# A change to a kernel

A Trainium2 kernel in raw Bass. Each change is traced through the code before it is run; then its result is given, and at the end why.

## The inputs

From the reference program:

~~~python
kernel_name = 'mk_dlrm_tower_d1_rec_r8_17b2c2'
~~~

The reference program's inputs, by name, type and shape:

~~~text
dense_ctx: float32 [2048, 16]
ids: int32 [2048, 32]
tbl_0: float32 [1000, 64]
tbl_1: float32 [125000, 64]
tbl_2: float32 [12500, 64]
tbl_3: float32 [1250, 64]
tbl_4: float32 [12500, 64]
tbl_5: float32 [125000, 64]
tbl_6: float32 [1000, 64]
tbl_7: float32 [12500, 64]
tbl_8: float32 [125000, 64]
tbl_9: float32 [1000, 64]
tbl_10: float32 [1000, 64]
tbl_11: float32 [1250, 64]
tbl_12: float32 [12500, 64]
tbl_13: float32 [12500, 64]
tbl_14: float32 [1250, 64]
tbl_15: float32 [1000, 64]
tbl_16: float32 [1250, 64]
tbl_17: float32 [12500, 64]
tbl_18: float32 [1250, 64]
tbl_19: float32 [12500, 64]
tbl_20: float32 [1000, 64]
tbl_21: float32 [1000, 64]
tbl_22: float32 [1000, 64]
tbl_23: float32 [12500, 64]
tbl_24: float32 [1250, 64]
tbl_25: float32 [1250, 64]
tbl_26: float32 [1250, 64]
tbl_27: float32 [1000, 64]
tbl_28: float32 [1250, 64]
tbl_29: float32 [1000, 64]
tbl_30: float32 [1000, 64]
tbl_31: float32 [1000, 64]
W_top1: float32 [512, 512]
b_top1: float32 [512]
W_top2: float32 [512, 256]
b_top2: float32 [256]
W_top3: float32 [256, 1]
L0_rec_kernel: float32 [64, 496, 64]
~~~

## The kernel

This version passes the check below.

~~~python
from contextlib import ExitStack
import concourse.bass as bass
from concourse import mybir
ALU = mybir.AluOpType
ACT = mybir.ActivationFunctionType
AX_X = mybir.AxisListType.X
F32 = mybir.dt.float32
I32 = mybir.dt.int32
U32 = mybir.dt.uint32
P = 128
BANK = 512
GF = 8
GS = GF // 2
T_RING = 3
SHARED_RING = 4
PAIRS = 128
EVERY = 4
CHUNKS = {4: range(0, 16), 8: range(16, 32), 12: range(32, 48), 16: range(48, 64)}
LAST_CHUNKS = {3: range(0, 64)}
EVAC_AFTER = 2
PAUSE_AFTER = 4
TR_STEP = (-4, 2, 10, 20)
Z_STEP = 6
MLP_STEP = {("l1", 0): (1, 17), ("l1", 1): (1, 21), ("l1", 2): (1, 24), ("l1", 3): (1, 29),
            ("l2", 0): (2, 16), ("l2", 1): (2, 21), ("l3", 0): (2, 25)}
BEFORE_LAST_STEP = MLP_STEP | {("l2", 0): (2, 0), ("l2", 1): (2, 4), ("l3", 0): (2, 8)}
LAST_STEP = {("l1", 0): 17, ("l1", 1): 19, ("l1", 2): 21, ("l1", 3): 23, ("l2", 0): 25, ("l2", 1): 27, ("l3", 0): 30}
def plan(fields):
    slots = []
    for h in range(fields // GF):
        for g in range(h):
            for a in range(GS * g, GS * g + GS):
                right = range(GF * h, GF * h + GF)
                slots.append((("cross", g, h, a), [[(2 * a + x, j) for j in right] for x in (0, 1)]))
        f = [GF * h + x for x in range(GF)]
        slots.append((("first", h, h, None),
                      [[(f[x], j) for j in f[2:8]] + [(f[4 + x], j) for j in f[6:8]] for x in (0, 1)]))
        slots.append((("second", h, h, None),
                      [[(f[2], j) for j in f[4:8]] + [(f[0], f[1]), (f[4], f[5])],
                       [(f[3], j) for j in f[4:8]] + [(f[3], f[2]), (f[7], f[6])]]))
    return slots
def runs(pairs):
    out = []
    for m, (i, _) in enumerate(pairs):
        if out and out[-1][0] == i:
            out[-1][2] += 1
        else:
            out.append([i, m, 1])
    return out
def z_columns(size, dense):
    at, columns = 0, {}
    for s in range(len(size)):
        if s % EVERY:
            columns[s] = at
            at += size[s]
    at += dense
    for s in range(0, len(size), EVERY):
        columns[s] = at
        at += size[s]
    return columns
def dlrm_tower(nc, dense, ids, tables, W1, b1, W2, b2, W3, KT, out):
    B, DC = dense.shape
    NF = len(tables)
    D = tables[0].shape[1]
    H1, H2 = W2.shape
    TILES = B // P
    NP = NF * (NF - 1) // 2
    GROUPS = NF // GF
    KC = W1.shape[0] // P
    M1, M2 = H1 // P, H2 // P
    SLOTS = plan(NF)
    NS = len(SLOTS)
    SIZE = [len(halves[0]) + len(halves[1]) for _, halves in SLOTS]
    K_AT = [sum(SIZE[:s]) for s in range(NS)]
    Z_AT = z_columns(SIZE, DC)
    DENSE_AT = (KC - 1) * P - DC
    assert Z_AT[0] == (KC - 1) * P and sum(SIZE[::EVERY]) == PAIRS and all(x == 2 * GF for x in SIZE[::EVERY])
    assert sum(SIZE) == NP and NP + DC == KC * P and 2 * D == P and TILES % 2 == 0
    STEPS = TILES * NS
    first_left = [min(s for s, (k, _) in enumerate(SLOTS) if k[1] == g) for g in range(GROUPS)]
    first_right = [min(s for s, (k, _) in enumerate(SLOTS) if k[2] == g) for g in range(GROUPS)]
    last_right = [max(s for s, (k, _) in enumerate(SLOTS) if k[2] == g) for g in range(GROUPS)]
    MLPS = [(2 * x, 2 * x + 1) for x in range(TILES // 2 - 1)] + [(TILES - 2,), (TILES - 1,)]
    SHARED = [(t, s) for t in range(TILES) for s in range(NS) if s % EVERY]
    shared_at = {x: n for n, x in enumerate(SHARED)}
    shared_tile = len(SHARED) // TILES
    batch_end = [NS * t + NS - EVERY for t in range(TILES)]
    chunk_at = {end + lag: (t, hs) for t, end in enumerate(batch_end)
                for lag, hs in (LAST_CHUNKS if t == TILES - 1 else CHUNKS).items()}
    evac_at = {end + max(CHUNKS) + EVAC_AFTER: t for t, end in enumerate(batch_end)}
    uses = []
    for t in range(TILES):
        for g in range(GROUPS):
            uses.append((max(-1, NS * t + TR_STEP[g]), "tr", t, g))
        if t < TILES - 1:
            uses.append((NS * (t + 1) + Z_STEP, "z", t, 0))
    for x, tiles in enumerate(MLPS[:-1]):
        steps = LAST_STEP if len(tiles) == 1 else BEFORE_LAST_STEP if len(MLPS[x + 1]) == 1 else MLP_STEP
        for (what, m), at in steps.items():
            at = NS * (tiles[-1] + at[0]) + at[1] if len(tiles) == 2 else NS * (TILES - 1) + at
            uses.append((at, what, x, m))
    uses.sort(key=lambda x: x[0])
    ordinal = {use[1:]: n for n, use in enumerate(uses)}
    uses_at = {}
    for n, (at, *use) in enumerate(uses):
        uses_at.setdefault(at, []).append((n, *use))
    ctx = ExitStack()
    with ctx:
        def sb(name, shape, dt):
            return ctx.enter_context(nc.sbuf_tensor(name, shape, dt))
        def sem(name):
            return ctx.enter_context(nc.semaphore(name))
        kst = sb("kst", [P, NP * D // 2], F32)
        E = sb("E", [P, 2, NF, D], F32)
        eT = sb("eT", [P, NF // 2, P], F32)
        prod = sb("prod", [P, SHARED_RING, 2 * BANK], F32)
        prod_b = sb("prod_b", [P, 2, D, PAIRS], F32)
        z = sb("z", [P, 2, KC * P], F32)
        zT = sb("zT", [P, KC, 2 * P], F32)
        h1T = sb("h1T", [P, M1, 2 * P], F32)
        h2T = sb("h2T", [P, M2, 2 * P], F32)
        w1 = sb("w1", [P, KC, H1], F32)
        w2 = sb("w2", [P, M1, H2], F32)
        w3 = sb("w3", [P, M2], F32)
        b1c = sb("b1c", [P, M1], F32)
        b2c = sb("b2c", [P, M2], F32)
        ident = sb("ident", [P, P], F32)
        idx = sb("idx", [P, TILES, NF], I32)
        y = sb("y", [1, B], F32)
        pause = sb("pause", [P, BANK], F32)
        T = ctx.enter_context(nc.psum_tensor("T", [P, T_RING, 2 * BANK], F32))
        psE = ctx.enter_context(nc.psum_tensor("psE", [P, BANK], F32))
        psZ = ctx.enter_context(nc.psum_tensor("psZ", [P, BANK], F32))
        idx_first = sem("idx_first")
        idx_rest = sem("idx_rest")
        gathered = [[sem(f"gathered{u}_{g}") for g in range(GROUPS)] for u in range(2)]
        dense_in = [sem(f"dense_in{u}") for u in range(2)]
        weights_in = sem("weights_in")
        k_in = [sem(f"k_in{s}") for s in range(NS)]
        ident_0 = sem("ident_0")
        ident_1 = sem("ident_1")
        paused = sem("paused")
        bank_full = sem("bank_full")
        bank_free = sem("bank_free")
        t_ready = sem("t_ready")
        mult_done = sem("mult_done")
        dve_reduced = sem("dve_reduced")
        act_reduced = sem("act_reduced")
        summed = sem("summed")
        z_block_out = sem("z_block_out")
        tail_pe = sem("tail_pe")
        tail_act = sem("tail_act")
        y_out = sem("y_out")
        def share(s):
            return {16: 7 if s % 8 == 2 else 8, 12: 5}[SIZE[s]]
        def k_cols(s):
            return slice(K_AT[s] * D // 2, (K_AT[s] + SIZE[s]) * D // 2)
        def place(t, s):
            return prod[:, shared_at[t, s] % SHARED_RING, :]
        def by_pair(t, s):
            if s % EVERY:
                return place(t, s)[:, 0:SIZE[s] * D].rearrange("p (x m h) -> p x m h", x=2, h=D)
            at = s // EVERY * 2 * GF
            return prod_b[:, t % 2, :, at:at + 2 * GF].rearrange("p h (x m) -> p x m h", x=2)
        def s_ring(t, s):
            return (NS * t + s) % T_RING
        block = ctx.enter_context(nc.Block())
        @block.sync
        def _(sp):
            def load_k(s):
                sp.dma_start(kst[:, k_cols(s)], KT[:, k_cols(s)]).then_inc(k_in[s], 16)
            def load_dense(t):
                sp.dma_start(z[:, t % 2, DENSE_AT:DENSE_AT + DC], dense[bass.ts(t, P), :]).then_inc(dense_in[t % 2], 16)
            def store_y(x):
                start, size = MLPS[x][0] * P, len(MLPS[x]) * P
                sp.dma_start(out[:, start:start + size], y[:, start:start + size]).then_inc(y_out, 16)
            sp.dma_start(idx[:, 0, :], ids[0:P, :]).then_inc(idx_first, 16)
            for s in range(first_right[1]):
                load_k(s)
            for g in range(1, GROUPS):
                sp.wait_ge(gathered[0][g - 1], 16 * GF)
                for s in range(first_right[g], last_right[g] + 1):
                    load_k(s)
                if g == 1:
                    sp.dma_start(idx[:, 1:TILES, :], ids[P:B, :].rearrange("(t p) f -> p t f", p=P)).then_inc(idx_rest, 16)
            load_dense(0)
            load_dense(1)
            sp.dma_start(w1[:, :, :], W1.rearrange("(k p) m -> p k m", p=P)).then_inc(weights_in, 16)
            sp.dma_start(w2[:, :, :], W2.rearrange("(k p) m -> p k m", p=P)).then_inc(weights_in, 16)
            sp.dma_start(w3[:, :], W3).then_inc(weights_in, 16)
            sp.dma_start(b1c[:, :], b1).then_inc(weights_in, 16)
            sp.dma_start(b2c[:, :], b2).then_inc(weights_in, 16)
            for t in range(TILES):
                if t >= 1 and t + 1 < TILES:
                    sp.wait_ge(bank_full, ordinal["z", t - 1, 0] + 1)
                    load_dense(t + 1)
                for x, tiles in enumerate(MLPS[:-1]):
                    if ordinal["l3", x, 0] < ordinal.get(("z", t, 0), len(uses)) and (
                            t == 0 or ordinal["l3", x, 0] >= ordinal["z", t - 1, 0]):
                        sp.wait_ge(bank_free, ordinal["l3", x, 0] + 1)
                        store_y(x)
            sp.wait_ge(tail_act, 2 + M1 + M2)
            store_y(len(MLPS) - 1)
            sp.wait_ge(y_out, 16 * len(MLPS))
        @block.gpsimd
        def _(pool):
            def gather(t, f):
                u, g = t % 2, f // GF
                if t == 0 and f == 0:
                    pool.wait_ge(idx_first, 16)
                if t == 1 and f == 0:
                    pool.wait_ge(idx_rest, 16)
                if t >= 1 and NS * (t - 1) + f > 0:
                    pool.wait_ge(mult_done, NS * (t - 1) + f)
                nc.gpsimd.indirect_dma_start(
                    out=E[:, u, f, :], out_offset=None, in_=tables[f],
                    in_offset=bass.IndirectOffsetOnAxis(ap=idx[:, t, f:f + 1].bitcast(U32), axis=0),
                ).then_inc(gathered[u][g], 16)
            def keep_apart(n):
                if n > 0:
                    pool.wait_ge(paused, n)
                nc.gpsimd.memset(pause[:, :], 0.0).then_inc(paused, 1)
            nc.gpsimd.memset(ident[:, :], 0.0).then_inc(ident_0, 1)
            for f in range(GF):
                gather(0, f)
                if f % PAUSE_AFTER == PAUSE_AFTER - 1:
                    keep_apart(f // PAUSE_AFTER)
            pool.wait_ge(ident_0, 1)
            nc.gpsimd.affine_select(out=ident[:, :], in_=ident[:, :], compare_op=ALU.not_equal, fill=1.0,
                                    base=0, pattern=[[-1, P]], channel_multiplier=1).then_inc(ident_1, 1)
            for f in range(GF, NF):
                gather(0, f)
                if f % PAUSE_AFTER == PAUSE_AFTER - 1:
                    keep_apart(f // PAUSE_AFTER)
            for t in range(1, TILES):
                for f in range(NF):
                    gather(t, f)
        @block.scalar
        def _(act):
            def evacuate(n, what, x, m):
                act.wait_ge(bank_full, n + 1)
                if what == "tr":
                    last = nc.scalar.activation(eT[:, GS * m:GS * m + GS, :], psE[:, :].rearrange("p (a b) -> p a b", b=P), ACT.Copy)
                elif what == "z":
                    at = x % 2 * P if x < TILES - 2 else 0
                    last = nc.scalar.activation(zT[:, 0:KC - 1, at:at + P], psE[:, 0:(KC - 1) * P].rearrange("p (k b) -> p k b", b=P), ACT.Copy)
                else:
                    size = len(MLPS[x]) * P
                    if what == "l1":
                        last = nc.scalar.activation(h1T[:, m, 0:size], psE[:, 0:size], ACT.Relu, bias=b1c[:, m:m + 1])
                    elif what == "l2":
                        last = nc.scalar.activation(h2T[:, m, 0:size], psE[:, 0:size], ACT.Relu, bias=b2c[:, m:m + 1])
                    else:
                        last = nc.scalar.activation(y[:, MLPS[x][0] * P:MLPS[x][0] * P + size], psE[0:1, 0:size], ACT.Copy)
                last.then_inc(bank_free, 1)
            def evacuate_block(t):
                at = t % 2 * P if t < TILES - 2 else 0
                act.wait_ge(summed, t + 1)
                nc.scalar.activation(zT[:, KC - 1, at:at + P], psZ[:, 0:P], ACT.Copy).then_inc(z_block_out, 1)
            def reduce(t, s):
                act.wait_ge(mult_done, NS * t + s + 1)
                if s == 1 and t >= 2:
                    act.wait_ge(bank_full, ordinal["z", t - 2, 0] + 1)
                for m in range(share(s), SIZE[s]):
                    x = place(t, s)[:, m * D:(m + 1) * D]
                    last = nc.scalar.activation(x, x, ACT.Copy, accum_out=z[:, t % 2, Z_AT[s] + m:Z_AT[s] + m + 1])
                last.then_inc(act_reduced, 1)
            for n, *use in uses_at.get(-1, []):
                evacuate(n, *use)
            first_layer = True
            for t in range(TILES):
                for s in range(NS):
                    if NS * t + s in evac_at:
                        evacuate_block(evac_at[NS * t + s])
                    for n, what, x, m in uses_at.get(NS * t + s + 1, []):
                        if what == "l1" and first_layer:
                            act.wait_ge(weights_in, 5 * 16)
                            first_layer = False
                        evacuate(n, what, x, m)
                    if NS * t + s == 0:
                        for n, *use in uses_at.get(0, []):
                            evacuate(n, *use)
                    if (t, s) in shared_at:
                        reduce(t, s)
            act.wait_ge(tail_pe, 1)
            nc.scalar.activation(zT[:, 0:KC - 1, 0:P], psE[:, 0:(KC - 1) * P].rearrange("p (k b) -> p k b", b=P), ACT.Copy).then_inc(tail_act, 1)
            evacuate_block(TILES - 1)
            for m in range(M1):
                act.wait_ge(tail_pe, 2 + m)
                nc.scalar.activation(h1T[:, m, 0:P], T[:, m // 2, m % 2 * BANK:m % 2 * BANK + P], ACT.Relu,
                                     bias=b1c[:, m:m + 1]).then_inc(tail_act, 1)
            for m in range(M2):
                act.wait_ge(tail_pe, 2 + M1 + m)
                nc.scalar.activation(h2T[:, m, 0:P], T[:, 2, m * BANK:m * BANK + P], ACT.Relu,
                                     bias=b2c[:, m:m + 1]).then_inc(tail_act, 1)
            act.wait_ge(tail_pe, 2 + M1 + M2)
            nc.scalar.activation(y[:, B - P:B], psE[0:1, 0:P], ACT.Copy).then_inc(tail_act, 1)
        @block.vector
        def _(dve):
            def multiply(t, s):
                (kind, g, h, _), _ = SLOTS[s]
                u = t % 2
                if s == first_right[h]:
                    dve.wait_ge(gathered[u][h], 16 * GF * (t // 2 + 1))
                dve.wait_ge(t_ready, NS * t + s + 1)
                if s % EVERY:
                    before = shared_at[t, s] - SHARED_RING + 1
                    if before > 0:
                        dve.wait_ge(act_reduced, before)
                        dve.wait_ge(dve_reduced, before)
                elif s == 0 and t >= 2:
                    dve.wait_ge(summed, t - 1)
                p = by_pair(t, s)
                ts = T[:, s_ring(t, s), :].rearrange("p (x m h) -> p x m h", x=2, h=D)
                right = E[:, u, GF * h:GF * h + GF, :]
                def twice(a, c):
                    return right[:, a:c, :].unsqueeze(1).broadcast_to([P, 2, c - a, D])
                if kind == "cross":
                    last = nc.vector.tensor_tensor(p, ts, twice(0, GF), ALU.mult)
                elif kind == "first":
                    nc.vector.tensor_tensor(p[:, :, 0:6, :], ts[:, :, 0:6, :], twice(2, 8), ALU.mult)
                    last = nc.vector.tensor_tensor(p[:, :, 6:8, :], ts[:, :, 6:8, :], twice(6, 8), ALU.mult)
                else:
                    nc.vector.tensor_tensor(p[:, :, 0:4, :], ts[:, :, 0:4, :], twice(4, 8), ALU.mult)
                    last = nc.vector.tensor_tensor(p[:, :, 4:6, :], ts[:, :, 4:6, :],
                                                   right.rearrange("p (k f) h -> p f k h", k=2)[:, 1:3, :, :], ALU.mult)
                last.then_inc(mult_done, 1)
            def reduce(t, s):
                k = share(s)
                dve.wait_ge(mult_done, NS * t + s + 1)
                nc.vector.tensor_reduce(z[:, t % 2, Z_AT[s]:Z_AT[s] + k], place(t, s)[:, 0:k * D].rearrange("p (n h) -> p n h", h=D),
                                        AX_X, ALU.add).then_inc(dve_reduced, 1)
            for at in range(STEPS + 1):
                t, s = at // NS, at % NS
                if at < STEPS:
                    multiply(t, s)
                    if s == 0 and t >= 2:
                        dve.wait_ge(bank_full, ordinal["z", t - 2, 0] + 1)
                if at >= 1 and ((at - 1) // NS, (at - 1) % NS) in shared_at:
                    reduce((at - 1) // NS, (at - 1) % NS)
        @block.tensor
        def _(pe):
            def transpose_group(t, g):
                pe.wait_ge(gathered[t % 2][g], 16 * GF * (t // 2 + 1))
                for a in range(GS):
                    f = GF * g + 2 * a
                    last = nc.tensor.transpose(psE[:, a * P:(a + 1) * P], E[:, t % 2, f:f + 2, :].rearrange("p f h -> p (f h)"), ident[:, :])
                last.then_inc(bank_full, 1)
            def transpose_z(t):
                pe.wait_ge(dve_reduced, shared_tile * (t + 1))
                pe.wait_ge(act_reduced, shared_tile * (t + 1))
                pe.wait_ge(dense_in[t % 2], 16 * (t // 2 + 1))
                for k in range(KC - 1):
                    last = nc.tensor.transpose(psE[:, k * P:(k + 1) * P], z[:, t % 2, k * P:(k + 1) * P], ident[:, :])
                return last
            def layer(o, w, src, blocks):
                for k in range(blocks):
                    last = nc.tensor.matmul(o, w(k), src[:, k, :], start=(k == 0), stop=(k == blocks - 1))
                return last
            def dense_layer(what, m, size, o):
                if what == "l1":
                    return layer(o, lambda k: w1[:, k, m * P:(m + 1) * P], zT[:, :, 0:size], KC)
                if what == "l2":
                    return layer(o, lambda k: w2[:, k, m * P:(m + 1) * P], h1T[:, :, 0:size], M1)
                return layer(o[0:1], lambda k: w3[:, k:k + 1], h2T[:, :, 0:size], M2)
            def use_bank(n, what, x, m):
                if n > 0:
                    pe.wait_ge(bank_free, n)
                if what == "tr":
                    transpose_group(x, m)
                elif what == "z":
                    transpose_z(x).then_inc(bank_full, 1)
                else:
                    if what == "l1" and x == 0 and m == 0:
                        pe.wait_ge(weights_in, 5 * 16)
                    if what == "l1" and m == 0:
                        pe.wait_ge(z_block_out, MLPS[x][-1] + 1)
                    size = len(MLPS[x]) * P
                    dense_layer(what, m, size, psE[:, 0:size]).then_inc(bank_full, 1)
            def products(t, s):
                (kind, g, h, _), halves = SLOTS[s]
                if t == 0:
                    pe.wait_ge(k_in[s], 16)
                if s == first_left[g]:
                    pe.wait_ge(bank_free, ordinal["tr", t, g] + 1)
                if kind != "cross":
                    pe.wait_ge(bank_free, ordinal["tr", t, h] + 1)
                if NS * t + s >= T_RING:
                    pe.wait_ge(mult_done, NS * t + s - T_RING + 1)
                parts = [runs(half) for half in halves]
                order = [(x, *part) for both in zip(*parts) for x, part in enumerate(both)]
                order += [(x, *part) for x in (0, 1) for part in parts[x][min(map(len, parts)):]]
                at = K_AT[s] * D // 2
                for x, i, m, w in order:
                    rows = slice(x * D, x * D + D)
                    assert i % 2 == x
                    last = nc.tensor.matmul(T[:, s_ring(t, s), x * BANK + m * D:x * BANK + (m + w) * D],
                                            eT[rows, i // 2, :], kst[rows, at + m * D:at + (m + w) * D], start=True, stop=True)
                last.then_inc(t_ready, 1)
            def sum_chunk(n, hs):
                if hs.start == 0:
                    pe.wait_ge(mult_done, batch_end[n] + 1)
                    if n > 0:
                        pe.wait_ge(z_block_out, n)
                for h in hs:
                    last = nc.tensor.matmul(psZ[:, 0:P], prod_b[:, n % 2, h, :], ident[:, :], is_transpose=True,
                                            start=(h == 0), stop=(h == D - 1))
                if hs.stop == D:
                    last.then_inc(summed, 1)
            pe.wait_ge(ident_1, 1)
            for n, *use in uses_at.get(-1, []):
                use_bank(n, *use)
            for at in range(STEPS):
                products(at // NS, at % NS)
                for n, *use in uses_at.get(at, []):
                    use_bank(n, *use)
                if at in chunk_at:
                    sum_chunk(*chunk_at[at])
            pe.wait_ge(bank_free, len(uses))
            transpose_z(TILES - 1).then_inc(tail_pe, 1)
            pe.wait_ge(tail_act, 1)
            pe.wait_ge(z_block_out, TILES)
            for m in range(M1):
                dense_layer("l1", m, P, T[:, m // 2, m % 2 * BANK:m % 2 * BANK + P]).then_inc(tail_pe, 1)
            pe.wait_ge(tail_act, 1 + M1)
            for m in range(M2):
                dense_layer("l2", m, P, T[:, 2, m * BANK:m * BANK + P]).then_inc(tail_pe, 1)
            pe.wait_ge(tail_act, 1 + M1 + M2)
            dense_layer("l3", 0, P, psE[:, 0:P]).then_inc(tail_pe, 1)
def kernel(**inputs):
    import numpy as np
    import concourse.bacc as bacc
    from concourse.bass_utils import run_bass_kernel_spmd
    nc = bacc.Bacc("TRN2", target_bir_lowering=False, num_devices=1)
    arrays = {}
    def given(name, a):
        a = np.ascontiguousarray(a)
        arrays[name] = a
        return nc.dram_tensor(name, a.shape, mybir.dt.from_np(a.dtype), kind="ExternalInput").ap()
    fields = inputs["ids"].shape[1]
    args = [given(n, inputs[n]) for n in ("dense_ctx", "ids")]
    args.append([given(f"tbl_{f}", inputs[f"tbl_{f}"]) for f in range(fields)])
    def number(i, j):
        i, j = min(i, j), max(i, j)
        return i * (fields - 1) - i * (i - 1) // 2 + j - i - 1
    slots = plan(fields)
    W1 = np.asarray(inputs["W_top1"])
    pairs = W1.shape[0] - inputs["dense_ctx"].shape[1]
    columns = z_columns([len(halves[0]) + len(halves[1]) for _, halves in slots], W1.shape[0] - pairs)
    rows = np.full(W1.shape[0], -1)
    for s, (_, halves) in enumerate(slots):
        for m, (i, j) in enumerate(halves[0] + halves[1]):
            rows[columns[s] + m] = number(i, j)
    rows[rows < 0] = np.arange(pairs, W1.shape[0])
    args += [given("W_top1", W1[rows]), given("b_top1", np.asarray(inputs["b_top1"]).reshape(-1, P).T),
             given("W_top2", inputs["W_top2"]), given("b_top2", np.asarray(inputs["b_top2"]).reshape(-1, P).T),
             given("W_top3", np.asarray(inputs["W_top3"]).reshape(-1, P).T)]
    k = np.asarray(inputs["L0_rec_kernel"])
    rows = [np.concatenate([k[:, number(i, j), :].T if i < j else k[:, number(i, j), :]
                            for _, halves in slots for i, j in halves[x]], axis=1) for x in (0, 1)]
    args.append(given("K_T", np.concatenate(rows, axis=0)))
    batch = inputs["ids"].shape[0]
    out = nc.dram_tensor("y_out_dram", (1, batch), F32, kind="ExternalOutput").ap()
    dlrm_tower(nc, *args, out)
    r = run_bass_kernel_spmd(nc, [arrays], core_ids=[0])
    return r.results[0]["y_out_dram"].reshape(batch, 1)
~~~

## The check

Each version is built for the chip and then run in the instruction-level simulator with its race detector on. The run must end, and the outputs must be finite and agree with the reference within bounds. A version can fail by a data race, a semaphore race, a deadlock, NaN or inf, wrong values, a read of memory that it has not written, or a refusal by the build. The simulator fills memory that was never written with NaN and refuses most reads of bytes that still belong to an earlier tile.

## Change 1, to the kernel above

~~~diff
--- before.py
+++ after.py
@@ -13,31 +13,45 @@
 GS = GF // 2
 T_RING = 3
 SHARED_RING = 4
-PAIRS = 128
-EVERY = 4
-CHUNKS = {4: range(0, 16), 8: range(16, 32), 12: range(32, 48), 16: range(48, 64)}
-LAST_CHUNKS = {3: range(0, 64)}
-EVAC_AFTER = 2
+TURNED_RING = 6
+BURST = 2
+SUM_LAG = 3
+QUAD = 32
+ORDER = ("first second",
+         "turned first turned turned second turned",
+         "cross turned cross first turned cross turned second cross turned",
+         "cross turned cross turned cross turned first turned cross turned second turned turned turned")
+TURNED_BLOCKS = {1: (0,), 2: (1,), 3: (0, 1)}
+CROSS_BLOCKS = {1: (), 2: (0,), 3: (2,)}
 PAUSE_AFTER = 4
 TR_STEP = (-4, 2, 10, 20)
 Z_STEP = 6
-MLP_STEP = {("l1", 0): (1, 17), ("l1", 1): (1, 21), ("l1", 2): (1, 24), ("l1", 3): (1, 29),
-            ("l2", 0): (2, 16), ("l2", 1): (2, 21), ("l3", 0): (2, 25)}
+MLP_STEP = {("l1", 0): (1, 13), ("l1", 1): (1, 17), ("l1", 2): (1, 24), ("l1", 3): (1, 31),
+            ("l2", 0): (2, 13), ("l2", 1): (2, 17), ("l3", 0): (2, 24)}
 BEFORE_LAST_STEP = MLP_STEP | {("l2", 0): (2, 0), ("l2", 1): (2, 4), ("l3", 0): (2, 8)}
 LAST_STEP = {("l1", 0): 17, ("l1", 1): 19, ("l1", 2): 21, ("l1", 3): 23, ("l2", 0): 25, ("l2", 1): 27, ("l3", 0): 30}
 def plan(fields):
     slots = []
     for h in range(fields // GF):
-        for g in range(h):
-            for a in range(GS * g, GS * g + GS):
-                right = range(GF * h, GF * h + GF)
-                slots.append((("cross", g, h, a), [[(2 * a + x, j) for j in right] for x in (0, 1)]))
         f = [GF * h + x for x in range(GF)]
-        slots.append((("first", h, h, None),
-                      [[(f[x], j) for j in f[2:8]] + [(f[4 + x], j) for j in f[6:8]] for x in (0, 1)]))
-        slots.append((("second", h, h, None),
-                      [[(f[2], j) for j in f[4:8]] + [(f[0], f[1]), (f[4], f[5])],
-                       [(f[3], j) for j in f[4:8]] + [(f[3], f[2]), (f[7], f[6])]]))
+        cross = [(g, a) for g in CROSS_BLOCKS.get(h, ()) for a in range(GS)]
+        turned = [(g, a) for g in TURNED_BLOCKS.get(h, ()) for a in range(GS)]
+        for kind in ORDER[h].split():
+            if kind == "cross":
+                g, a = cross.pop(0)
+                slots.append(((kind, g, h, a), [[(GF * g + 2 * a + x, j) for j in f] for x in (0, 1)]))
+            elif kind == "turned":
+                g, a = turned.pop(0)
+                slots.append(((kind, g, h, a), [[(GF * g + 2 * m + x, j) for m in range(GS) for j in f[2 * a:2 * a + 2]]
+                                                for x in (0, 1)]))
+            elif kind == "first":
+                slots.append(((kind, h, h, None),
+                              [[(f[x], j) for j in f[2:8]] + [(f[4 + x], j) for j in f[6:8]] for x in (0, 1)]))
+            else:
+                slots.append(((kind, h, h, None),
+                              [[(f[2], j) for j in f[4:8]] + [(f[0], f[1]), (f[4], f[5])],
+                               [(f[3], j) for j in f[4:8]] + [(f[3], f[2]), (f[7], f[6])]]))
+        assert not cross and not turned
     return slots
 def runs(pairs):
     out = []
@@ -47,16 +61,17 @@
         else:
             out.append([i, m, 1])
     return out
-def z_columns(size, dense):
-    at, columns = 0, {}
-    for s in range(len(size)):
-        if s % EVERY:
-            columns[s] = at
-            at += size[s]
-    at += dense
-    for s in range(0, len(size), EVERY):
-        columns[s] = at
-        at += size[s]
+def z_columns(slots, dense):
+    at, k, columns = 0, 0, []
+    upright = sum(len(halves[0]) + len(halves[1]) for (kind, *_), halves in slots if kind != "turned")
+    for (kind, *_), halves in slots:
+        n = len(halves[0]) + len(halves[1])
+        if kind != "turned":
+            columns.append(list(range(at, at + n)))
+            at += n
+        else:
+            columns.append([upright + dense + q % 2 * P + q // 2 * QUAD + 2 * k + j for q in range(n // 2) for j in (0, 1)])
+            k += 1
     return columns
 def dlrm_tower(nc, dense, ids, tables, W1, b1, W2, b2, W3, KT, out):
     B, DC = dense.shape
@@ -72,22 +87,26 @@
     NS = len(SLOTS)
     SIZE = [len(halves[0]) + len(halves[1]) for _, halves in SLOTS]
     K_AT = [sum(SIZE[:s]) for s in range(NS)]
-    Z_AT = z_columns(SIZE, DC)
-    DENSE_AT = (KC - 1) * P - DC
-    assert Z_AT[0] == (KC - 1) * P and sum(SIZE[::EVERY]) == PAIRS and all(x == 2 * GF for x in SIZE[::EVERY])
+    UPRIGHT = [s for s in range(NS) if SLOTS[s][0][0] != "turned"]
+    TURNED = [s for s in range(NS) if SLOTS[s][0][0] == "turned"]
+    Z_COLUMNS = z_columns(SLOTS, DC)
+    Z_AT = {s: Z_COLUMNS[s][0] for s in UPRIGHT}
+    DENSE_AT = sum(SIZE[s] for s in UPRIGHT)
+    ZB = (DENSE_AT + DC) // P
+    assert DENSE_AT + DC == ZB * P and len(TURNED) == QUAD // 2 and KC == ZB + 2 and len(TURNED) % BURST == 0
     assert sum(SIZE) == NP and NP + DC == KC * P and 2 * D == P and TILES % 2 == 0
     STEPS = TILES * NS
     first_left = [min(s for s, (k, _) in enumerate(SLOTS) if k[1] == g) for g in range(GROUPS)]
     first_right = [min(s for s, (k, _) in enumerate(SLOTS) if k[2] == g) for g in range(GROUPS)]
+    first_upright = [min(s for s, (k, _) in enumerate(SLOTS) if k[2] == g and k[0] != "turned") for g in range(GROUPS)]
+    first_turned = {h: min(s for s, (k, _) in enumerate(SLOTS) if k[2] == h and k[0] == "turned") for h in TURNED_BLOCKS}
     last_right = [max(s for s, (k, _) in enumerate(SLOTS) if k[2] == g) for g in range(GROUPS)]
     MLPS = [(2 * x, 2 * x + 1) for x in range(TILES // 2 - 1)] + [(TILES - 2,), (TILES - 1,)]
-    SHARED = [(t, s) for t in range(TILES) for s in range(NS) if s % EVERY]
-    shared_at = {x: n for n, x in enumerate(SHARED)}
-    shared_tile = len(SHARED) // TILES
-    batch_end = [NS * t + NS - EVERY for t in range(TILES)]
-    chunk_at = {end + lag: (t, hs) for t, end in enumerate(batch_end)
-                for lag, hs in (LAST_CHUNKS if t == TILES - 1 else CHUNKS).items()}
-    evac_at = {end + max(CHUNKS) + EVAC_AFTER: t for t, end in enumerate(batch_end)}
+    upright_at = {(t, s): len(UPRIGHT) * t + n for t in range(TILES) for n, s in enumerate(UPRIGHT)}
+    turned_at = {(t, s): len(TURNED) * t + n for t in range(TILES) for n, s in enumerate(TURNED)}
+    bursts = len(TURNED) // BURST
+    burst_at = {NS * t + TURNED[BURST * n + BURST - 1] + SUM_LAG: (t, n) for t in range(TILES) for n in range(bursts)}
+    evac_at = {NS * t + TURNED[-1] + SUM_LAG: t for t in range(TILES - 1)}
     uses = []
     for t in range(TILES):
         for g in range(GROUPS):
@@ -112,10 +131,10 @@
             return ctx.enter_context(nc.semaphore(name))
         kst = sb("kst", [P, NP * D // 2], F32)
         E = sb("E", [P, 2, NF, D], F32)
-        eT = sb("eT", [P, NF // 2, P], F32)
+        eT = sb("eT", [P, 2, NF // 2, P], F32)
         prod = sb("prod", [P, SHARED_RING, 2 * BANK], F32)
-        prod_b = sb("prod_b", [P, 2, D, PAIRS], F32)
-        z = sb("z", [P, 2, KC * P], F32)
+        prod_t = sb("prod_t", [P, TURNED_RING, 2 * BANK], F32)
+        z = sb("z", [P, 2, ZB * P], F32)
         zT = sb("zT", [P, KC, 2 * P], F32)
         h1T = sb("h1T", [P, M1, 2 * P], F32)
         h2T = sb("h2T", [P, M2, 2 * P], F32)
@@ -125,6 +144,7 @@
         b1c = sb("b1c", [P, M1], F32)
         b2c = sb("b2c", [P, M2], F32)
         ident = sb("ident", [P, P], F32)
+        ones = sb("ones", [P, 2 * QUAD - 2], F32)
         idx = sb("idx", [P, TILES, NF], I32)
         y = sb("y", [1, B], F32)
         pause = sb("pause", [P, BANK], F32)
@@ -139,6 +159,8 @@
         k_in = [sem(f"k_in{s}") for s in range(NS)]
         ident_0 = sem("ident_0")
         ident_1 = sem("ident_1")
+        ones_0 = sem("ones_0")
+        ones_1 = sem("ones_1")
         paused = sem("paused")
         bank_full = sem("bank_full")
         bank_free = sem("bank_free")
@@ -152,16 +174,13 @@
         tail_act = sem("tail_act")
         y_out = sem("y_out")
         def share(s):
-            return {16: 7 if s % 8 == 2 else 8, 12: 5}[SIZE[s]]
+            return {16: 5, 12: 4}[SIZE[s]]
         def k_cols(s):
             return slice(K_AT[s] * D // 2, (K_AT[s] + SIZE[s]) * D // 2)
         def place(t, s):
-            return prod[:, shared_at[t, s] % SHARED_RING, :]
-        def by_pair(t, s):
-            if s % EVERY:
-                return place(t, s)[:, 0:SIZE[s] * D].rearrange("p (x m h) -> p x m h", x=2, h=D)
-            at = s // EVERY * 2 * GF
-            return prod_b[:, t % 2, :, at:at + 2 * GF].rearrange("p h (x m) -> p x m h", x=2)
+            return prod[:, upright_at[t, s] % SHARED_RING, :]
+        def place_turned(t, s):
+            return prod_t[:, turned_at[t, s] % TURNED_RING, :]
         def s_ring(t, s):
             return (NS * t + s) % T_RING
         block = ctx.enter_context(nc.Block())
@@ -240,10 +259,10 @@
             def evacuate(n, what, x, m):
                 act.wait_ge(bank_full, n + 1)
                 if what == "tr":
-                    last = nc.scalar.activation(eT[:, GS * m:GS * m + GS, :], psE[:, :].rearrange("p (a b) -> p a b", b=P), ACT.Copy)
+                    last = nc.scalar.activation(eT[:, x % 2, GS * m:GS * m + GS, :], psE[:, :].rearrange("p (a b) -> p a b", b=P), ACT.Copy)
                 elif what == "z":
                     at = x % 2 * P if x < TILES - 2 else 0
-                    last = nc.scalar.activation(zT[:, 0:KC - 1, at:at + P], psE[:, 0:(KC - 1) * P].rearrange("p (k b) -> p k b", b=P), ACT.Copy)
+                    last = nc.scalar.activation(zT[:, 0:ZB, at:at + P], psE[:, 0:ZB * P].rearrange("p (k b) -> p k b", b=P), ACT.Copy)
                 else:
                     size = len(MLPS[x]) * P
                     if what == "l1":
@@ -255,11 +274,11 @@
                 last.then_inc(bank_free, 1)
             def evacuate_block(t):
                 at = t % 2 * P if t < TILES - 2 else 0
-                act.wait_ge(summed, t + 1)
-                nc.scalar.activation(zT[:, KC - 1, at:at + P], psZ[:, 0:P], ACT.Copy).then_inc(z_block_out, 1)
+                act.wait_ge(summed, bursts * (t + 1))
+                nc.scalar.activation(zT[:, ZB:KC, at:at + P], psZ[:, 0:2 * P].rearrange("p (k b) -> p k b", b=P), ACT.Copy).then_inc(z_block_out, 1)
             def reduce(t, s):
                 act.wait_ge(mult_done, NS * t + s + 1)
-                if s == 1 and t >= 2:
+                if s == UPRIGHT[0] and t >= 2:
                     act.wait_ge(bank_full, ordinal["z", t - 2, 0] + 1)
                 for m in range(share(s), SIZE[s]):
                     x = place(t, s)[:, m * D:(m + 1) * D]
@@ -280,10 +299,10 @@
                     if NS * t + s == 0:
                         for n, *use in uses_at.get(0, []):
                             evacuate(n, *use)
-                    if (t, s) in shared_at:
+                    if (t, s) in upright_at:
                         reduce(t, s)
             act.wait_ge(tail_pe, 1)
-            nc.scalar.activation(zT[:, 0:KC - 1, 0:P], psE[:, 0:(KC - 1) * P].rearrange("p (k b) -> p k b", b=P), ACT.Copy).then_inc(tail_act, 1)
+            nc.scalar.activation(zT[:, 0:ZB, 0:P], psE[:, 0:ZB * P].rearrange("p (k b) -> p k b", b=P), ACT.Copy).then_inc(tail_act, 1)
             evacuate_block(TILES - 1)
             for m in range(M1):
                 act.wait_ge(tail_pe, 2 + m)
@@ -298,19 +317,27 @@
         @block.vector
         def _(dve):
             def multiply(t, s):
-                (kind, g, h, _), _ = SLOTS[s]
+                (kind, g, h, a), _ = SLOTS[s]
                 u = t % 2
-                if s == first_right[h]:
+                dve.wait_ge(t_ready, NS * t + s + 1)
+                if kind == "turned":
+                    if s == first_turned[h]:
+                        dve.wait_ge(bank_free, ordinal["tr", t, h] + 1)
+                    n = turned_at[t, s] - TURNED_RING
+                    if n >= 0:
+                        dve.wait_ge(summed, n // BURST + 1)
+                    j = (GF * h) // 2 + a
+                    nc.vector.tensor_tensor(place_turned(t, s).rearrange("p (q b) -> p q b", b=P),
+                                            T[:, s_ring(t, s), :].rearrange("p (q b) -> p q b", b=P),
+                                            eT[:, u, j:j + 1, :].broadcast_to([P, 2 * GS, P]), ALU.mult).then_inc(mult_done, 1)
+                    return
+                if s == first_upright[h]:
                     dve.wait_ge(gathered[u][h], 16 * GF * (t // 2 + 1))
-                dve.wait_ge(t_ready, NS * t + s + 1)
-                if s % EVERY:
-                    before = shared_at[t, s] - SHARED_RING + 1
-                    if before > 0:
-                        dve.wait_ge(act_reduced, before)
-                        dve.wait_ge(dve_reduced, before)
-                elif s == 0 and t >= 2:
-                    dve.wait_ge(summed, t - 1)
-                p = by_pair(t, s)
+                before = upright_at[t, s] - SHARED_RING + 1
+                if before > 0:
+                    dve.wait_ge(act_reduced, before)
+                    dve.wait_ge(dve_reduced, before)
+                p = place(t, s)[:, 0:SIZE[s] * D].rearrange("p (x m h) -> p x m h", x=2, h=D)
                 ts = T[:, s_ring(t, s), :].rearrange("p (x m h) -> p x m h", x=2, h=D)
                 right = E[:, u, GF * h:GF * h + GF, :]
                 def twice(a, c):
@@ -330,13 +357,17 @@
                 dve.wait_ge(mult_done, NS * t + s + 1)
                 nc.vector.tensor_reduce(z[:, t % 2, Z_AT[s]:Z_AT[s] + k], place(t, s)[:, 0:k * D].rearrange("p (n h) -> p n h", h=D),
                                         AX_X, ALU.add).then_inc(dve_reduced, 1)
+            nc.vector.memset(ones[:, :], 0.0).then_inc(ones_0, 1)
+            dve.wait_ge(ones_0, 1)
+            for x in (0, 1):
+                nc.vector.memset(ones[x * D:x * D + D, QUAD - 2 + x:QUAD - 1 + x], 1.0).then_inc(ones_1, 1)
             for at in range(STEPS + 1):
                 t, s = at // NS, at % NS
                 if at < STEPS:
                     multiply(t, s)
-                    if s == 0 and t >= 2:
+                    if s == UPRIGHT[0] and t >= 2:
                         dve.wait_ge(bank_full, ordinal["z", t - 2, 0] + 1)
-                if at >= 1 and ((at - 1) // NS, (at - 1) % NS) in shared_at:
+                if at >= 1 and ((at - 1) // NS, (at - 1) % NS) in upright_at:
                     reduce((at - 1) // NS, (at - 1) % NS)
         @block.tensor
         def _(pe):
@@ -347,10 +378,10 @@
                     last = nc.tensor.transpose(psE[:, a * P:(a + 1) * P], E[:, t % 2, f:f + 2, :].rearrange("p f h -> p (f h)"), ident[:, :])
                 last.then_inc(bank_full, 1)
             def transpose_z(t):
-                pe.wait_ge(dve_reduced, shared_tile * (t + 1))
-                pe.wait_ge(act_reduced, shared_tile * (t + 1))
+                pe.wait_ge(dve_reduced, len(UPRIGHT) * (t + 1))
+                pe.wait_ge(act_reduced, len(UPRIGHT) * (t + 1))
                 pe.wait_ge(dense_in[t % 2], 16 * (t // 2 + 1))
-                for k in range(KC - 1):
+                for k in range(ZB):
                     last = nc.tensor.transpose(psE[:, k * P:(k + 1) * P], z[:, t % 2, k * P:(k + 1) * P], ident[:, :])
                 return last
             def layer(o, w, src, blocks):
@@ -383,30 +414,41 @@
                     pe.wait_ge(k_in[s], 16)
                 if s == first_left[g]:
                     pe.wait_ge(bank_free, ordinal["tr", t, g] + 1)
-                if kind != "cross":
+                if kind in ("first", "second"):
                     pe.wait_ge(bank_free, ordinal["tr", t, h] + 1)
                 if NS * t + s >= T_RING:
                     pe.wait_ge(mult_done, NS * t + s - T_RING + 1)
+                at = K_AT[s] * D // 2
+                if kind == "turned":
+                    for m in range(GS):
+                        for x in (0, 1):
+                            rows = slice(x * D, x * D + D)
+                            last = nc.tensor.matmul(T[:, s_ring(t, s), x * BANK + m * P:x * BANK + (m + 1) * P],
+                                                    kst[rows, at + m * P:at + (m + 1) * P], eT[rows, t % 2, GS * g + m, :],
+                                                    start=True, stop=True)
+                    last.then_inc(t_ready, 1)
+                    return
                 parts = [runs(half) for half in halves]
                 order = [(x, *part) for both in zip(*parts) for x, part in enumerate(both)]
                 order += [(x, *part) for x in (0, 1) for part in parts[x][min(map(len, parts)):]]
-                at = K_AT[s] * D // 2
                 for x, i, m, w in order:
                     rows = slice(x * D, x * D + D)
                     assert i % 2 == x
                     last = nc.tensor.matmul(T[:, s_ring(t, s), x * BANK + m * D:x * BANK + (m + w) * D],
-                                            eT[rows, i // 2, :], kst[rows, at + m * D:at + (m + w) * D], start=True, stop=True)
+                                            eT[rows, t % 2, i // 2, :], kst[rows, at + m * D:at + (m + w) * D], start=True, stop=True)
                 last.then_inc(t_ready, 1)
-            def sum_chunk(n, hs):
-                if hs.start == 0:
-                    pe.wait_ge(mult_done, batch_end[n] + 1)
-                    if n > 0:
-                        pe.wait_ge(z_block_out, n)
-                for h in hs:
-                    last = nc.tensor.matmul(psZ[:, 0:P], prod_b[:, n % 2, h, :], ident[:, :], is_transpose=True,
-                                            start=(h == 0), stop=(h == D - 1))
-                if hs.stop == D:
-                    last.then_inc(summed, 1)
+            def sum_burst(t, n):
+                pe.wait_ge(mult_done, NS * t + TURNED[BURST * n + BURST - 1] + 1)
+                if n == 0 and t == 0:
+                    pe.wait_ge(ones_1, 2)
+                if n == 0 and t > 0:
+                    pe.wait_ge(z_block_out, t)
+                for k in range(BURST * n, BURST * n + BURST):
+                    p = place_turned(t, TURNED[k])
+                    for c in range(P // QUAD):
+                        last = nc.tensor.matmul(psZ[c * QUAD:(c + 1) * QUAD, 0:2 * P], ones[:, QUAD - 2 - 2 * k:2 * QUAD - 2 - 2 * k],
+                                                p[:, 2 * c * P:(2 * c + 2) * P], start=(k == 0), stop=(k == len(TURNED) - 1))
+                last.then_inc(summed, 1)
             pe.wait_ge(ident_1, 1)
             for n, *use in uses_at.get(-1, []):
                 use_bank(n, *use)
@@ -414,8 +456,11 @@
                 products(at // NS, at % NS)
                 for n, *use in uses_at.get(at, []):
                     use_bank(n, *use)
-                if at in chunk_at:
-                    sum_chunk(*chunk_at[at])
+                if at in burst_at:
+                    sum_burst(*burst_at[at])
+            for at in range(STEPS, STEPS + SUM_LAG):
+                if at in burst_at:
+                    sum_burst(*burst_at[at])
             pe.wait_ge(bank_free, len(uses))
             transpose_z(TILES - 1).then_inc(tail_pe, 1)
             pe.wait_ge(tail_act, 1)
@@ -446,11 +491,11 @@
     slots = plan(fields)
     W1 = np.asarray(inputs["W_top1"])
     pairs = W1.shape[0] - inputs["dense_ctx"].shape[1]
-    columns = z_columns([len(halves[0]) + len(halves[1]) for _, halves in slots], W1.shape[0] - pairs)
+    columns = z_columns(slots, W1.shape[0] - pairs)
     rows = np.full(W1.shape[0], -1)
     for s, (_, halves) in enumerate(slots):
         for m, (i, j) in enumerate(halves[0] + halves[1]):
-            rows[columns[s] + m] = number(i, j)
+            rows[columns[s][m]] = number(i, j)
     rows[rows < 0] = np.arange(pairs, W1.shape[0])
     args += [given("W_top1", W1[rows]), given("b_top1", np.asarray(inputs["b_top1"]).reshape(-1, P).T),
              given("W_top2", inputs["W_top2"]), given("b_top2", np.asarray(inputs["b_top2"]).reshape(-1, P).T),
~~~

### Trace

1. Hunks in diff order.
 - Constants: ring of 6 for turned products, bursts of 2, lag 3, new `ORDER`, moved `MLP_STEP`.
 - `plan`: slots reordered, new kind "turned". `z_columns`: now one list per slot.
 - Sizes: `UPRIGHT`, `TURNED`, `ZB`, `burst_at`, `evac_at`.
 - Buffers: `eT` doubled, `prod_b` replaced by `prod_t`, `z` narrowed, `ones` added. Semaphores `ones_0`, `ones_1`.
 - ACT: `eT[:, x % 2, ...]`, `zT[:, 0:ZB]`, `zT[:, ZB:KC]` from 256 columns of `psZ`.
 - DVE: turned multiply, `ones` memsets, moved gathered wait.
 - PE: turned products, `sum_burst`, drain loop after STEPS.
 - Host: W1 rows permuted by `columns[s][m]`.

2. Counts. The four `TR_STEP` entries imply 32 fields. `ORDER` gives 2+6+10+14 = 32 slots. Turned slots are 2,4,5,7,9,12,14,17,19,21,23,25,27,29,30,31 (16). Upright slots: 8 cross and 4 "first" of 16 pairs, 4 "second" of 12, 128+64+48 = 240. With 256 turned pairs the sum is 496 = 32·31/2. The blocks cover (h,g) = (1,0), (2,0), (2,1), (3,0), (3,1), (3,2), each once. `DENSE_AT + DC == ZB * P` holds for DC 16: ZB 2, KC 4. The asserts hold.

3. Does a turned product give the right numbers? `kst[rows, at + m*P ...]` holds pairs (m,j0),(m,j1), because halves run over m, then two j. As the stationary operand it gives 128 output rows (j,h); the moving `eT[rows, t % 2, GS*g+m, :]` is field GF*g+2m+x, the half's left field. Output column is x*512+m*128, so q = 4x+m. The multiply uses `eT[:, u, j:j+1, :]` with j = 4h+a, whose rows are fields 2a and 2a+1 of group h. The layouts match.

4. Does the reduction land in the expected rows? `ones` has ones at rows 0–63 column 30 and rows 64–127 column 31. Slice 30-2k to 62-2k puts them at local columns 2k, 2k+1; k=0 uses 30..61, k=15 uses 0..31, within 62. Quadrant c takes q = 2c, 2c+1. Result: partition 32c+2k+j, column block q%2. `z_columns` says 256 + q%2*128 + q//2*32 + 2k+j; the host enumerates x, m, j likewise. W1 rows agree; dense fills 240..255.

5. PSUM accumulation. Four groups share the psZ bank, one per quadrant, with `start=(k == 0)`. The Trainium skill's PSUM page states that on trn2 a first matmul clears the bank only over the 32-partition quadrants it writes, so the four starts do not erase each other. All 32 rows of each quadrant are written, so `psZ[:, 0:2*P]` is fully defined.

6. Operand legality. Sum matmul: stationary [128,32], moving [128,256] fp32, output at partitions 0/32/64/96, one bank. The TensorE page lists 0/32/64/96 as tile positions, the column coming from the output's start. Partition 96 is the one new position the builder could dislike; nothing printed rejects it. Turned products keep half x in bank x, so the two row tiles never share a bank. The turned multiply has one PSUM input and one SBUF input. Memsets start at partitions 0 and 64.

7. Space. `prod_b` frees 65536 B per partition and `z` 2048; `prod_t` adds 24576, `eT` 8192, `ones` 248. SBUF shrinks. PSUM stays 6+1+1 banks.

8. Is `eT` overwritten while tile t-2 still reads it? ACT evacuates only after `bank_full`, after the PE transpose, after `gathered[t % 2][g]`, whose DMAs waited for `mult_done` ≥ 32(t-1). That covers every multiply of tile t-2, hence DVE reads and, through `t_ready`, PE reads. The same wait protects `E`.

9. Does each reader wait for its `eT` write? PE: `first_left` is 0, 3, 11, 24. Turned slot 2 (g=0) follows slot 0's wait, slot 9 (g=1) follows slot 3, cross slot 18 (g=2) follows slot 11. DVE turned slots wait `bank_free, ordinal["tr", t, h] + 1` at 2, 9, 19; later ones follow in program order. Uprights wait `gathered` at `first_upright` 0, 3, 8, 18.

10. Can those DVE waits deadlock? Slot 9 needs the group-2 transpose, issued at PE step 10, after slot 9's own products. Step 10 needs `mult_done` ≥ 8, slots 0–7. ACT evacuates that use at its step 9, after `reduce(0,8)`, which needs `mult_done` 9, slots 0–8. Neither needs slot 9. Slot 19: PE step 20 needs 18, ACT needs 19; both come earlier. Slot 2: PE step 2 needs none, and ACT evacuates at s=1 after `reduce(0,0)`. No cycle.

11. `prod_t` ring. Index i waits for `(i-6)//2 + 1` bursts; 16 is even, so bursts number continuously, 8 per tile. Bursts run at steps 7,10,15,20,24,28,32,34. Index 6 (slot 14) needs one, step 7. Index 14 (slot 30) needs five, step 24. Index 20 (step 41) needs eight, step 34, whose products need only `mult_done` 32. The last tile's bursts at STEPS and STEPS+2 fall in `range(STEPS, STEPS + SUM_LAG)`. Dictionary keys do not collide.

12. psZ handover. ACT waits `summed` 8(t+1) at step 32(t+1)+2, matching the last burst there. On PE, the group-1 transpose comes first in that step; ACT evacuates it one step earlier, then waits. The next tile's first burst, step 32(t+1)+7, waits `z_block_out`. Burst 0 of tile 0 waits `ones_1` 2, and the whole-`ones` memset is ordered before by `ones_0`.

13. Upright ring. The wait of n-3 reduces covers index n-4, the old occupant. `z` reuse: `UPRIGHT[0]` is 0, so ACT and DVE wait for z(t-2) before tile t's first reduce. z transposes need 16(t+1) reduces from both engines; the last upright, slot 28, is finished well before step 32(t+1)+6.

14. zT and hidden layers. For tiles 0,1, l1 runs at 64+13..31; the next zT write is tile 2's block at 98, after ACT has evacuated l1 m=3. l2 at 109 and 113, next l1 write at 141. For the last pairs l2 runs at 0, 4 and l3 at 8, before LAST l1 at 17. Tail: PE waits `tail_act` 1 and `z_block_out` TILES; T is free because the last burst waited `mult_done` STEPS.

15. No fault was found. The riskiest new access is the DVE read of `eT` beside later ACT rewrites; `dve.wait_ge(bank_free, ordinal["tr", t, h] + 1)` orders the read, and the gather's `mult_done` wait orders the rewrite. The remaining doubt is a build rule on the partition-96 output. Forecast: the version should pass.

Verdict before the run: it passes the check (chance of passing: 86 in 100).

### Result

The version passed the check.

## Why change 1 passed

A near version failed with a data race:

~~~text
RaceCondition: Serialization hazard (Pool instruction with Q7 core 4 writing SBUF partitions 64-79 then Pool instruction with Q7 core 0 writing SBUF partitions 64-79): the earlier instruction is Pool instruction #18 and engine Pool is only synchronized with Pool instructions through #11 when the current instruction issues; two Q7 cores both reading, or both writing, the same 16 SBUF partitions at the same time can corrupt data and hang the Pool engine (seen on trn2 hardware). Make the Pool engine wait for the earlier instruction's completion before it issues the current one.
Earlier instruction:
[cut]
~~~

From that version to this one:

~~~diff
--- before.py
+++ after.py
@@ -241,5 +241,4 @@
                 nc.gpsimd.memset(pause[:, :], 0.0).then_inc(paused, 1)
             nc.gpsimd.memset(ident[:, :], 0.0).then_inc(ident_0, 1)
-            nc.gpsimd.memset(ones[:, :], 0.0).then_inc(ones_0, 1)
             for f in range(GF):
                 gather(0, f)
@@ -249,7 +248,4 @@
             nc.gpsimd.affine_select(out=ident[:, :], in_=ident[:, :], compare_op=ALU.not_equal, fill=1.0,
                                     base=0, pattern=[[-1, P]], channel_multiplier=1).then_inc(ident_1, 1)
-            pool.wait_ge(ones_0, 1)
-            for x in (0, 1):
-                nc.gpsimd.memset(ones[x * D:x * D + D, QUAD - 2 + x:QUAD - 1 + x], 1.0).then_inc(ones_1, 1)
             for f in range(GF, NF):
                 gather(0, f)
@@ -362,4 +358,8 @@
                 nc.vector.tensor_reduce(z[:, t % 2, Z_AT[s]:Z_AT[s] + k], place(t, s)[:, 0:k * D].rearrange("p (n h) -> p n h", h=D),
                                         AX_X, ALU.add).then_inc(dve_reduced, 1)
+            nc.vector.memset(ones[:, :], 0.0).then_inc(ones_0, 1)
+            dve.wait_ge(ones_0, 1)
+            for x in (0, 1):
+                nc.vector.memset(ones[x * D:x * D + D, QUAD - 2 + x:QUAD - 1 + x], 1.0).then_inc(ones_1, 1)
             for at in range(STEPS + 1):
                 t, s = at // NS, at % NS
@@ -415,5 +415,5 @@
                 if s == first_left[g]:
                     pe.wait_ge(bank_free, ordinal["tr", t, g] + 1)
-                if kind != "cross":
+                if kind in ("first", "second"):
                     pe.wait_ge(bank_free, ordinal["tr", t, h] + 1)
                 if NS * t + s >= T_RING:
~~~

The quiet risk is where `ones` is built. The 1.0 for the second half goes to rows 64 up, through `ones[x * D:x * D + D, ...]` with x = 1. The message states the deciding rule: two Q7 cores may not both write the same 16 partitions unless the Pool engine has waited for the earlier instruction.

In the near version that memset ran on `nc.gpsimd`. Its operand starts at partition 64, so core 0 served 64-79, while a full-height instruction starting at 0 gives those rows to core 4. The wait `pool.wait_ge(ones_0, 1)` covered the early zero fill of `ones`, but nothing that Pool issued after it. The `affine_select` on `ident`, which stood just before it, and the second `pause` memset before that were not waited for.

This version fills `ones` with `nc.vector.memset`, so the Pool engine never issues a compute instruction that starts at partition 64; its memsets and the `affine_select` start at 0. `dve.wait_ge(ones_0, 1)` orders the zero fill before the two 1.0 writes, and `pe.wait_ge(ones_1, 2)` orders both before the first burst.

The four `start=(k == 0)` groups in `psZ` are kept apart by the per-quadrant clear that the Trainium skill's PSUM page states.

The trace in hindsight. The forecast was right. The slot lists, burst steps 7 to 34, the `eT` waits and the byte counts all recount as written.

Steps 8 to 12 decided it, by closing the `eT` rewrite, the slot 2, 9 and 19 waits, the `prod_t` ring and the `psZ` handover. Step 12 also closed the order of the `ones` writes, but neither it nor step 6 asked why the engine writing rows 64 up matters, which is where the near version failed.

The result settles step 6's open doubt for the build and the simulator: the output at partition 96 is accepted. A chip was not run.

To carry over. When a change adds a Pool compute instruction whose operand starts at a partition other than 0, check that a wait or an explicit drain on the Pool engine covers earlier Pool instructions that, from another start, write the partitions it writes or read the partitions it reads, even in a different buffer, or that the work sits on another engine.
